# A change to a kernel

A Trainium2 kernel in Tile. Each change is traced through the code before it is run; then its result is given, and at the end why.

## The inputs

From the reference program:

~~~python
kernel_name = 'mk_macaron_d1_jaxref_r4_16e6c2'
_drawn_inputs = setup_inputs
def setup_inputs(seed: int=0):
    np.random.seed(seed)
    _w = jnp.asarray
    def _L0_attn_setup():
        import jax, jax.numpy as jnp
        import numpy as np
        B, T, C = (4, 1024, 256)
        H = 16
        LS = 64
        EPS = 1e-06
        def rmsnorm(x, w):
            xf = x.astype(jnp.float32)
            y = xf * jax.lax.rsqrt(jnp.mean(xf * xf, axis=-1, keepdims=True) + EPS)
            return y.astype(x.dtype) * w
        key = jax.random.key(seed)
        k1, k2, k3 = jax.random.split(key, 3)
        x = jax.random.normal(k1, (B, T, C), dtype=jnp.float32)
        w_qkv = jax.random.normal(k2, (C, 3 * C), dtype=jnp.float32) * (1.0 / np.sqrt(C))
        ln_w = jnp.ones((C,), dtype=jnp.float32)
        w_proj = jax.random.normal(k3, (C, C), dtype=jnp.float32) * (1.0 / np.sqrt(C))
        return {'x': x, 'w_qkv': w_qkv, 'ln_w': ln_w, 'w_proj': w_proj}
    _L0_attn_in = _L0_attn_setup()
    def _L0_ffn_setup():
        import jax, jax.numpy as jnp
        import numpy as np
        B, S, H = (4, 512, 256)
        E, K = (8, 2)
        I_R, I_S = (4 * H, 8 * H)
        CAP_FACTOR = 1.25
        SCALE = 1.0
        key = jax.random.key(seed)
        ks = jax.random.split(key, 9)
        std = 0.02
        return {'x': jax.random.normal(ks[0], (B, S, H), jnp.float32), 'router_w': std * jax.random.normal(ks[1], (E, H), jnp.float32), 'rg': std * jax.random.normal(ks[2], (E, H, I_R), jnp.float32), 'ru': std * jax.random.normal(ks[3], (E, H, I_R), jnp.float32), 'rd': std * jax.random.normal(ks[4], (E, I_R, H), jnp.float32), 'sg': std * jax.random.normal(ks[5], (H, I_S), jnp.float32), 'su': std * jax.random.normal(ks[6], (H, I_S), jnp.float32), 'sd': std * jax.random.normal(ks[7], (I_S, H), jnp.float32)}
    _L0_ffn_in = _L0_ffn_setup()
    _d = {'L0_attn_x': _L0_attn_in['x'], 'L0_attn_w_qkv': _L0_attn_in['w_qkv'], 'L0_attn_ln_w': _L0_attn_in['ln_w'], 'L0_attn_w_proj': _L0_attn_in['w_proj'], 'L0_ffn_router_w': _L0_ffn_in['router_w'], 'L0_ffn_rg': _L0_ffn_in['rg'], 'L0_ffn_ru': _L0_ffn_in['ru'], 'L0_ffn_rd': _L0_ffn_in['rd'], 'L0_ffn_sg': _L0_ffn_in['sg'], 'L0_ffn_su': _L0_ffn_in['su'], 'L0_ffn_sd': _L0_ffn_in['sd']}
    _x0 = _d['L0_attn_x']
    _d['L0_attn_x'] = jax.random.normal(jax.random.fold_in(jax.random.key(seed), 1), (2, 2048, 256), dtype=_x0.dtype)
    del _x0
    return _d
def setup_inputs(seed=0):
    import zlib
    import numpy as np
    out = dict(_drawn_inputs(seed))
    spreads = {'L0_attn_ln_w': (1.0, 0.2)}
    factors = {'L0_ffn_router_w': 3.758, 'L0_ffn_rg': 3.293, 'L0_ffn_ru': 3.254, 'L0_ffn_rd': 3.248}
    for name, (base, spread) in spreads.items():
        noise = np.random.default_rng([zlib.crc32(name.encode()), seed]).standard_normal(out[name].shape)
        drawn = base * np.exp(spread * noise) if base else spread * noise
        out[name] = jnp.asarray(drawn.astype(out[name].dtype))
    for name, factor in factors.items():
        out[name] = (out[name] * factor).astype(out[name].dtype)
    return out
~~~

## The kernel

This version passes the check below.

~~~python
from contextlib import ExitStack, nullcontext
import concourse.bass as bass
import concourse.tile as tile
from concourse import mybir
from concourse._compat import with_exitstack
from concourse.masks import make_identity
F32 = mybir.dt.float32
F32R = mybir.dt.float32r
F16 = mybir.dt.float16
BF16 = mybir.dt.bfloat16
I32 = mybir.dt.int32
U32 = mybir.dt.uint32
AF = mybir.ActivationFunctionType
ALU = mybir.AluOpType
AX = mybir.AxisListType
PSUM = bass.MemoryType.PSUM
DRAM = bass.MemoryType.DRAM
P = 128
H = 256
T = 4096
XW = 260
RT = 10
NB = 8
BT = 512
E = 8
CAP = 640
IR = 1024
IS = 2048
LN_EPS = 1e-5
RMS_EPS = 1.1920929e-07
SUBS = ((0, 384), (384, 256))
TERMS = ((0, 0), (0, 1), (1, 0))
class Ring:
    def __init__(self, pool):
        self.x = [pool.tile([P, 2, RT * P], F32R, name=f"ring{i}") for i in range(2)]
        self.pos = 4
        self.segs = []
    def take(self, n, align=1):
        p = -(-self.pos // align) * align
        self.pos = p + n
        seg = {"p": p, "n": n, "free": False}
        self.segs.append(seg)
        return seg
    def may(self, seg, t):
        q = seg["p"] + t % seg["n"] - RT
        return all(s["free"] for s in self.segs if s is not seg and s["p"] <= q < s["p"] + s["n"])
    def col(self, seg, t):
        return (seg["p"] + t % seg["n"]) % RT * P
    def runs(self, seg, t, nt):
        out = []
        while nt:
            c = self.col(seg, t)
            n = min(nt, RT - c // P)
            out.append((c, n))
            t, nt = t + n, nt - n
        return out
class Net:
    def __init__(self, ctx, tc):
        self.tc = tc
        self.nc = nc = tc.nc
        pool = lambda name, bufs, **k: ctx.enter_context(tc.tile_pool(name=name, bufs=bufs, **k))
        self.cst = pool("cst", 1)
        self.wsh = pool("wsh", 1)
        self.tok = pool("tok", 6)
        self.ring = Ring(pool("xt", 1))
        self.sm = pool("sm", 2)
        self.dr = pool("dr", 1, space=DRAM)
        self.ps_gu = pool("ps_gu", 3, space=PSUM)
        self.pend = None
        self.anchor = None
        c = self.cst
        self.ident = c.tile([P, P], F32, name="ident")
        make_identity(nc, self.ident)
        self.tri = c.tile([P, P], BF16, name="tri")
        nc.gpsimd.memset(self.tri, 1.0)
        nc.gpsimd.affine_select(
            out=self.tri, in_=self.tri, pattern=[[1, P]], compare_op=ALU.is_gt,
            fill=0.0, base=0, channel_multiplier=-1)
        self.ones = c.tile([P, P], BF16, name="ones")
        nc.gpsimd.memset(self.ones, 1.0)
        self.iota8 = c.tile([P, E], F32, name="iota8")
        for e in range(E):
            nc.gpsimd.memset(self.iota8[:, e:e + 1], float(e))
        self.mhalf = c.tile([P, 8], F32, name="mhalf")
        nc.gpsimd.memset(self.mhalf, -0.5)
        self.e1 = c.tile([P, 4], F32, name="e1")
        nc.gpsimd.memset(self.e1, 2.718281828459045)
        tk = c.tile([P, 32], I32, name="tk")
        nc.gpsimd.iota(tk, pattern=[[P, 32]], base=0, channel_multiplier=1)
        self.tokid = c.tile([P, 32], F32, name="tokid")
        nc.vector.tensor_copy(self.tokid, tk)
    def phase(self, name, ntok, nout, nx=1):
        ctx = ExitStack()
        tc = self.tc
        pool = lambda n, bufs, **k: ctx.enter_context(
            tc.tile_pool(name=f"{name}_{n}", bufs=bufs, reuse_waits="tile", **k))
        self.ntok = ntok
        self.hp = pool("hp", 2)
        self.xs = pool("xs", nx)
        self.raw = pool("raw", 2)
        self.at = pool("at", 1)
        self.ps_out = pool("po", nout, space=PSUM)
        self.ps_m = pool("pm", 5 - nout, space=PSUM)
        ctx.callback(lambda: self.defer(None))
        return ctx
    def m1(self, shape, dt, name):
        return self.ps_m.tile(shape, dt, name=name, tag="m")
    def defer(self, f):
        p, self.pend = self.pend, f
        if p is not None:
            p()
    def split(self, hi, lo, src, eng="act"):
        nc = self.nc
        if eng == "act":
            nc.scalar.copy(hi, src)
        else:
            nc.vector.tensor_copy(hi, src)
        nc.vector.tensor_tensor(out=lo, in0=src, in1=hi.bitcast(F32), op=ALU.subtract)
    def load_router(self, router_w):
        nc = self.nc
        r = self.raw.tile([E, H], F32, name="rtr", tag="raw2")
        nc.sync.dma_start(out=r, in_=router_w)
        self.rwt = self.cst.tile([P, 2, P], F32R, name="rwt")
        nc.vector.memset(self.rwt.bitcast(F32), 0.0)
        p = self.m1([P, 2, E], F32, "prt")
        for k in range(2):
            nc.tensor.transpose(p[:, k, :], r[:, k * P:(k + 1) * P], self.ident[:E, :E])
        self.split(self.rwt[:, :, 0:E], self.rwt[:, :, E:2 * E], p)
    def load_shared(self, sg, su, sd):
        nc = self.nc
        w = self.wsh
        self.sgu = w.tile([P, 16, 2, 2, 2, P], F32R, name="sgu")
        self.sdw = w.tile([P, 16, 2, H], F32R, name="sdw")
        for c in range(0, 16, 2):
            r = self.raw.tile([P, 2, 2, 2 * P], F32, name=f"rs{c}", tag="raw")
            for i, s in enumerate((sg, su)):
                nc.sync.dma_start(
                    out=r[:, i], in_=s[:, c * P:(c + 2) * P].rearrange("(k p) f -> p k f", p=P))
            for j in range(2):
                src = r[:, :, :, j * P:(j + 1) * P]
                self.split(self.sgu[:, c + j, 0], self.sgu[:, c + j, 1], src)
            r2 = self.raw.tile([P, 2, H], F32, name=f"rd{c}", tag="raw2")
            nc.sync.dma_start(out=r2, in_=sd[c * P:(c + 2) * P].rearrange("(k p) f -> p k f", p=P))
            self.split(self.sdw[:, c:c + 2, 0], self.sdw[:, c:c + 2, 1], r2)
    def stats(self, x, mv, rstd):
        nc = self.nc
        st = self.sm.tile([P, 6], F32, name="st")
        nc.vector.bn_stats(out=st, in_=x)
        nc.vector.bn_aggr(out=mv, in_=st)
        ve = self.sm.tile([P, 1], F32, name="ve")
        nc.vector.tensor_scalar_add(ve, mv[:, 1:2], LN_EPS)
        nc.gpsimd.tensor_tensor(out=rstd, in0=ve, in1=self.mhalf[:, :1], op=ALU.pow)
    def normalize(self, x, X, mv, rstd):
        self.nc.vector.tensor_scalar(
            out=X, in0=x, scalar1=mv[:, 0:1], scalar2=rstd, op0=ALU.subtract, op1=ALU.mult)
    def transpose_split(self, X, hi, lo):
        p = self.m1([P, 2, P], F32, "ptx")
        for k in range(2):
            self.nc.tensor.transpose(p[:, k, :], X[:, k * P:(k + 1) * P], self.ident)
        self.split(hi, lo, p)
    def to_ring(self, X, seg, t):
        c = self.ring.col(seg, t)
        self.transpose_split(X, *[x[:, :, c:c + P] for x in self.ring.x])
    def front_new(self):
        fb = {"X": [None] * 4, "n": 0}
        fb["mv"] = self.sm.tile([P, 4, 2], F32, name="mv")
        fb["rstd"] = self.sm.tile([P, 4], F32, name="rstd")
        return fb
    def route_init(self, n):
        nc = self.nc
        c = self.cst
        R = {"sc": False, "key": f"scatter{n}"}
        R["run"] = c.tile([P, E], BF16, name=f"run{n}")
        nc.gpsimd.memset(R["run"], 0.0)
        R["xg"] = self.dr.tile([E * CAP, XW], F32, name=f"xg{n}")
        R["acc"] = self.dr.tile([T, H], F32, name=f"acc{n}")
        return R
    def logits(self, fb, t0, nt):
        nc = self.nc
        p = self.m1([P, nt, 2 * E], F32, "pl")
        if nt == 1:
            (c, _), = self.ring.runs(fb["seg"], t0, 1)
            for k in range(2):
                for a in range(2):
                    nc.tensor.matmul(
                        p[:, 0, :], lhsT=self.ring.x[a][:, k, c:c + P], rhs=self.rwt[:, k, 0:2 * E],
                        start=(k == 0 and a == 0), stop=(k == 1 and a == 1))
        else:
            pl = self.m1([P, nt * P], F32, "plt")
            n = 0
            for c, m in self.ring.runs(fb["seg"], t0, nt):
                for k in range(2):
                    for a in range(2):
                        nc.tensor.matmul(
                            pl[:, n:n + m * P], lhsT=self.rwt[:, k, :], rhs=self.ring.x[a][:, k, c:c + m * P],
                            start=(k == 0 and a == 0), stop=(k == 1 and a == 1))
                n += m * P
            lt = self.xs.tile([2 * E, BT], F32, name="lt", bufs=1)[:, :n]
            nc.scalar.copy(lt, pl[:2 * E])
            for t in range(nt):
                nc.tensor.transpose(p[:, t, :], lt[:, t * P:(t + 1) * P], self.ident[:2 * E, :2 * E])
        if t0 == 0:
            fb["L"] = self.sm.tile([P, 4, E], F32, name="L")
        L = fb["L"][:, t0:t0 + nt, :]
        nc.vector.tensor_copy(L, p[:, :, 0:E])
        nc.vector.tensor_tensor(out=L, in0=L, in1=p[:, :, E:2 * E], op=ALU.add)
        yield
    def route(self, R, b, fb):
        nc = self.nc
        sm = self.sm
        mv, rstd = fb["mv"], fb["rstd"]
        js = slice(b * 4, b * 4 + 4)
        rs = sm.tile([P, 4], F32, name="rs")
        nc.vector.tensor_tensor(out=rs, in0=rstd, in1=rstd, op=ALU.mult)
        nc.vector.tensor_tensor(out=rs, in0=rs, in1=mv[:, :, 1], op=ALU.mult)
        nc.vector.tensor_scalar_add(rs, rs, RMS_EPS)
        nc.gpsimd.tensor_tensor(out=rs, in0=rs, in1=self.mhalf[:, :4], op=ALU.pow)
        yield
        L = fb["L"]
        nc.vector.tensor_tensor(out=L, in0=L, in1=rs.unsqueeze(2).to_broadcast([P, 4, E]), op=ALU.mult)
        mx = sm.tile([P, 4, E], F32, name="mx")
        ix = sm.tile([P, 4, E], U32, name="ix")
        for t in range(4):
            nc.vector.max(out=mx[:, t, :], in_=L[:, t, :])
            nc.vector.max_index(out=ix[:, t, :], in_max=mx[:, t, :], in_values=L[:, t, :])
        dl = sm.tile([P, 4], F32, name="dl")
        nc.vector.tensor_tensor(out=dl, in0=mx[:, :, 1], in1=mx[:, :, 0], op=ALU.subtract)
        nc.gpsimd.tensor_tensor(out=dl, in0=self.e1, in1=dl, op=ALU.pow)
        ef = sm.tile([P, 4, 2], F32, name="ef")
        nc.vector.tensor_copy(ef, ix[:, :, 0:2])
        yield
        oh = sm.tile([P, 4, 2, E], F32, name="oh")
        nc.vector.tensor_tensor(
            out=oh, in0=ef.unsqueeze(3).to_broadcast([P, 4, 2, E]),
            in1=self.iota8.unsqueeze(1).unsqueeze(1).to_broadcast([P, 4, 2, E]), op=ALU.is_equal)
        M = sm.tile([P, 4, E], BF16, name="M")
        nc.vector.tensor_tensor(out=M, in0=oh[:, :, 0, :], in1=oh[:, :, 1, :], op=ALU.add)
        C = sm.tile([P, 4, E], BF16, name="C")
        nc.vector.tensor_copy(C[:, 0, :], R["run"])
        for t in range(3):
            nc.vector.tensor_tensor(out=C[:, t + 1, :], in0=C[:, t, :], in1=M[:, t, :], op=ALU.add)
        nc.vector.tensor_tensor(out=R["run"], in0=C[:, 3, :], in1=M[:, 3, :], op=ALU.add)
        yield
        pp = self.m1([P, 4, E], F32, "pp")
        nc.tensor.matmul(pp, lhsT=self.tri, rhs=M, start=True, stop=False)
        nc.tensor.matmul(pp, lhsT=self.ones, rhs=C, start=False, stop=True)
        pk = sm.tile([P, 4, 2, E], F32, name="pk")
        nc.vector.tensor_tensor(
            out=pk, in0=oh, in1=pp.unsqueeze(2).to_broadcast([P, 4, 2, E]), op=ALU.mult)
        pos = sm.tile([P, 4, 2], F32, name="pos")
        nc.vector.tensor_reduce(out=pos, in_=pk, axis=AX.X, op=ALU.add)
        yield
        df = sm.tile([P, 4, 2], F32, name="df")
        nc.vector.scalar_tensor_tensor(
            out=df, in0=ef, scalar=float(CAP), in1=pos, op0=ALU.mult, op1=ALU.add)
        nc.vector.tensor_scalar(
            out=pos, in0=pos, scalar1=float(CAP), scalar2=8192.0, op0=ALU.is_ge, op1=ALU.mult)
        nc.vector.tensor_tensor(out=df, in0=df, in1=pos, op=ALU.add)
        di = sm.tile([P, 4, 2], I32, name="di")
        nc.vector.tensor_copy(di, df)
        w1 = sm.tile([P, 4], F32, name="w1")
        nc.vector.tensor_scalar_add(w1, dl, 1.0)
        nc.vector.reciprocal(w1, w1)
        nc.vector.tensor_scalar_mul(w1, w1, 0.5)
        nc.vector.tensor_tensor(out=dl, in0=dl, in1=w1, op=ALU.mult)
        nc.vector.tensor_tensor(out=w1, in0=w1, in1=dl, op=ALU.subtract)
        yield
        for t in range(4):
            with self.tc.issue_after(self.anchor.ins) if self.anchor else nullcontext():
                self.scatter(R, b, fb, t, di, w1, dl, ef)
            yield
    def scatter(self, R, b, fb, t, di, w1, dl, ef):
        nc = self.nc
        if True:
            X = fb["X"][t]
            for c, v in ((0, self.tokid[:, b * 4 + t:b * 4 + t + 1]), (1, w1[:, t:t + 1]), (2, dl[:, t:t + 1]),
                         (3, ef[:, t, 0:1])):
                nc.gpsimd.tensor_copy(X[:, H + c:H + c + 1], v)
            for k in range(2):
                i = nc.gpsimd.indirect_dma_start(
                    out=R["xg"][:, :],
                    out_offset=bass.IndirectOffsetOnAxis(ap=di[:, t, k:k + 1], axis=0),
                    in_=X, in_offset=None, bounds_check=E * CAP - 1, oob_is_err=False).ins
                if R["sc"]:
                    self.tc.declare_no_dep(i, group=R["key"], reason="each scatter writes rows of its own")
                R["sc"] = True
                self.tc.add_to_no_dep_group(R["key"], i)
    def gate_up(self, wc, runs, h, tanh=False):
        nc = self.nc
        n = sum(m for _, m in runs) * P
        ps = []
        for i in range(2):
            p = self.ps_gu.tile([P, n], F32, name="pgu", tag="gu")
            o = 0
            for c, m in runs:
                j = 0
                for k in range(2):
                    for (w, a) in TERMS:
                        nc.tensor.matmul(
                            p[:, o:o + m * P], lhsT=wc[:, w, i, k, :], rhs=self.ring.x[a][:, k, c:c + m * P],
                            start=(j == 0), stop=(j == 5))
                        j += 1
                o += m * P
            ps.append(p)
            if i == 0:
                s = self.hp.tile([P, BT], F32, name="sl", tag="sl")[:, :n]
                if tanh:
                    nc.scalar.activation(s, p, AF.Tanh, scale=0.5)
                    nc.vector.scalar_tensor_tensor(
                        out=s, in0=s, scalar=1.0, in1=p, op0=ALU.add, op1=ALU.mult)
                else:
                    nc.scalar.activation(s, p, AF.Silu)
                yield
        nc.vector.tensor_tensor(out=s, in0=s, in1=ps[1], op=ALU.mult)
        self.split(h[0], h[1], s)
        yield
    def down(self, outs, nt, h, wd, c, nch):
        nc = self.nc
        for t in range(nt):
            o = outs[t // 2][:, (t % 2) * H:(t % 2 + 1) * H]
            for j, (a, w) in enumerate(TERMS):
                nc.tensor.matmul(
                    o, lhsT=h[a][:, t * P:(t + 1) * P], rhs=wd[:, w, :],
                    start=(c == 0 and j == 0 and t % 2 == 0), stop=(c == nch - 1 and j == 2),
                    skip_group_check=True)
    def hbuf(self):
        hh = self.hp.tile([P, self.ntok], F32R, name="hh")
        hl = self.hp.tile([P, self.ntok], F32R, name="hl")
        return hh, hl
    def res_load(self, src, b):
        res = []
        for i in range(2):
            r = self.tok.tile([P, 2, H], F32, name="xr", bufs=2)
            self.nc.sync.dma_start(
                out=r, in_=src[b * BT + i * 2 * P:b * BT + (i + 1) * 2 * P].rearrange("(t p) f -> p t f", p=P))
            res.append(r)
        return res
    def shared(self, b, seg, src, dst, tanh=False, res=None):
        nc = self.nc
        outs = [self.ps_out.tile([P, BT], F32, name="po", tag="po") for _ in range(2)]
        for c in range(16):
            if c == 2 and res is None:
                res = self.res_load(src, b)
            h = self.hbuf()
            yield from self.gate_up(self.sgu[:, c], self.ring.runs(seg, 0, 4), h, tanh)
            def fin(c=c, h=h):
                self.down(outs, 4, h, self.sdw[:, c], c, 16)
                if c < 15:
                    return
                for i in range(2):
                    nc.vector.scalar_tensor_tensor(
                        out=res[i], in0=outs[i].rearrange("p (t f) -> p t f", f=H), scalar=0.25 if tanh else 0.5,
                        in1=res[i], op0=ALU.mult, op1=ALU.add)
                    nc.sync.dma_start(
                        out=dst[b * BT + i * 2 * P:b * BT + (i + 1) * 2 * P].rearrange("(t p) f -> p t f", p=P),
                        in_=res[i])
            self.defer(fin)
            yield
    def expert_load(self, R, e, hold):
        nc = self.nc
        xe = [None] * 5
        hold["id"] = self.sm.tile([P, 5], I32, name="eid")
        hold["w"] = self.sm.tile([P, 5], F32, name="ew")
        for t in range(7):
            if t < 5:
                xe[t] = self.tok.tile([P, XW], F32, name="y")
                nc.sync.dma_start(out=xe[t], in_=R["xg"][e * CAP + t * P:e * CAP + (t + 1) * P])
            if t == 1:
                hold["seg"] = self.ring.take(5, 5)
            if t >= 2:
                x = xe[t - 2]
                self.to_ring(x, hold["seg"], t - 2)
                w = hold["w"][:, t - 2:t - 1]
                nc.gpsimd.tensor_copy(hold["id"][:, t - 2:t - 1], x[:, H:H + 1])
                nc.vector.tensor_scalar(
                    out=w, in0=x[:, H + 3:H + 4], scalar1=float(e), scalar2=x[:, H + 1:H + 2],
                    op0=ALU.is_equal, op1=ALU.mult)
                nc.vector.tensor_tensor(out=w, in0=w, in1=x[:, H + 2:H + 3], op=ALU.add)
            yield
    def experts(self, R, rg, ru, rd, cur, after):
        nc = self.nc
        for e in range(E):
            seg, ids, wts = cur["seg"], cur["id"], cur["w"]
            outs = [self.ps_out.tile([P, BT], F32, name="po", tag="po") for _ in range(3)]
            cur = {}
            nxt = self.expert_load(R, e + 1, cur) if e < E - 1 else after()
            for c in range(8):
                r = self.raw.tile([P, 2, 2, P], F32, name="re", tag="raw")
                for i, s in enumerate((rg, ru)):
                    nc.sync.dma_start(
                        out=r[:, i], in_=s[e, :, c * P:(c + 1) * P].rearrange("(k p) f -> p k f", p=P))
                r2 = self.raw.tile([P, H], F32, name="re2", tag="raw2")
                nc.sync.dma_start(out=r2, in_=rd[e, c * P:(c + 1) * P])
                wc = self.raw.tile([P, 2, 2, 2, P], F32R, name="wc")
                self.split(wc[:, 0], wc[:, 1], r)
                wd = self.raw.tile([P, 2, H], F32R, name="wd")
                self.split(wd[:, 0], wd[:, 1], r2)
                h = self.hbuf()
                for t0, n in SUBS:
                    hs = [a[:, t0:t0 + n] for a in h]
                    for _ in self.gate_up(wc, self.ring.runs(seg, t0 // P, n // P), hs):
                        pass
                def fin(e=e, c=c, h=h, wd=wd, outs=outs, ids=ids, wts=wts):
                    self.down(outs, 5, h, wd, c, 8)
                    if c < 7:
                        return
                    key = R["key"], e
                    for t in range(5):
                        eo = self.raw.tile([P, H], F32, name="eo", bufs=4)
                        o = outs[t // 2][:, (t % 2) * H:(t % 2 + 1) * H]
                        if t % 2:
                            nc.scalar.activation(eo, o, AF.Copy, scale=wts[:, t:t + 1])
                        else:
                            nc.vector.tensor_scalar_mul(eo, o, wts[:, t:t + 1])
                        i = nc.gpsimd.indirect_dma_start(
                            out=R["acc"][:, :], out_offset=bass.IndirectOffsetOnAxis(ap=ids[:, t:t + 1], axis=0),
                            in_=eo, in_offset=None, bounds_check=T - 1, oob_is_err=False, compute_op=ALU.add).ins
                        if t:
                            self.tc.declare_no_dep(i, group=str(key), reason="an expert's tokens are distinct")
                        self.tc.add_to_no_dep_group(str(key), i)
                self.defer(fin)
                next(nxt, None)
            seg["free"] = True
            for _ in nxt:
                pass
    def attn_init(self, w_qkv, ln_w, w_proj):
        nc = self.nc
        a = self.at
        self.wqkv = a.tile([P, 2, 2, 3 * H], F32R, name="wqkv")
        self.wpr = a.tile([P, 2, 2, H], F32R, name="wpr")
        for k in range(2):
            for c0, n in ((0, 2 * H), (2 * H, H)):
                r = a.tile([P, 2 * H], F32, name="rq", tag="q32")[:, :n]
                nc.sync.dma_start(out=r, in_=w_qkv[k * P:(k + 1) * P, c0:c0 + n])
                self.split(self.wqkv[:, 0, k, c0:c0 + n], self.wqkv[:, 1, k, c0:c0 + n], r)
        wp = w_proj.rearrange("(j r c) f -> r j c f", r=2, c=16)
        for k in range(2):
            r = a.tile([P, H], F32, name="rp", tag="yy")
            for j in range(8):
                nc.sync.dma_start(out=r[j * 16:(j + 1) * 16], in_=wp[k, j])
            self.split(self.wpr[:, 0, k], self.wpr[:, 1, k], r)
        self.lnw = a.tile([P, H], F32, name="lnw")
        nc.sync.dma_start(out=self.lnw, in_=ln_w.unsqueeze(0).to_broadcast([P, H]))
        self.id16 = a.tile([P, P], F16, name="id16")
        nc.vector.tensor_copy(self.id16, self.ident)
        self.mask = a.tile([P, 64], F32, name="mask")
        m2 = a.tile([P, 64], F32, name="m2")
        for m, base in ((self.mask, 0), (m2, -64)):
            nc.gpsimd.memset(m, 0.0)
            nc.gpsimd.affine_select(
                out=m, in_=m, pattern=[[-1, 64]], compare_op=ALU.is_ge, fill=-3.0e38,
                base=base, channel_multiplier=1)
        nc.vector.tensor_copy(self.mask[64:P], m2[64:P])
        self.QS = a.tile([P, 8, 2, 2, 4, 16], F16, name="QS")
        nc.gpsimd.memset(self.QS, 0.0)
        self.V2 = []
        for i in range(2):
            v = a.tile([P, 2, 2, 8, 34], F16, name=f"V2{i}")
            nc.gpsimd.memset(v[:, :, 0, :, 32:33], 1.0)
            nc.gpsimd.memset(v[:, :, 1, :, 32:33], 0.0)
            self.V2.append(v)
    def attn_tile(self, R, j, x2, new_fb):
        nc = self.nc
        a = self.at
        y = self.tok.tile([P, H], F32, name="y")
        nc.sync.dma_start(out=y, in_=R["acc"][j * P:(j + 1) * P])
        yield
        yield
        mv = self.sm.tile([P, 2], F32, name="amv")
        rstd = self.sm.tile([P, 1], F32, name="arstd")
        self.stats(y, mv, rstd)
        yield
        X = a.tile([P, H], F32, name="Xa")
        self.normalize(y, X, mv, rstd)
        yield
        V2 = self.V2[j % 2]
        hi = a.tile([P, 2, P], F32R, name="axh")
        lo = a.tile([P, 2, P], F32R, name="axl")
        self.transpose_split(X, hi, lo)
        yield
        yield
        pqk = self.m1([P, 2, H], F32, "pqk")
        self.project(pqk.rearrange("p a b -> p (a b)"), hi, lo, self.wqkv[:, :, :, 0:2 * H])
        ss = self.sm.tile([P, 2], F32, name="ss")
        qk = a.tile([P, 2, H], F32, name="qk", tag="q32")
        for i in range(2):
            nc.scalar.activation(qk[:, i, :], pqk[:, i, :], AF.Square, accum_out=ss[:, i:i + 1])
        nc.vector.tensor_scalar(
            out=ss, in0=ss, scalar1=1.0 / H, scalar2=1e-6, op0=ALU.mult, op1=ALU.add)
        nc.gpsimd.tensor_tensor(out=ss, in0=ss, in1=self.mhalf[:, :2], op=ALU.pow)
        yield
        yield
        for i in range(2):
            nc.vector.scalar_tensor_tensor(
                out=qk[:, i, :], in0=pqk[:, i, :], scalar=ss[:, i:i + 1], in1=self.lnw,
                op0=ALU.mult, op1=ALU.mult)
        for i in range(2):
            if i == 0:
                for r in range(2):
                    src = qk[:, 0, :].rearrange("p (j r c) -> p j r c", r=2, c=16)[:, :, r, :]
                    src = src.unsqueeze(2).to_broadcast([P, 8, 2, 16])
                    s = self.QS[:, :, r, r]
                    nc.scalar.copy(s[:, :, 0:2, :], src)
                    self.anchor = nc.gpsimd.tensor_tensor(
                        out=s[:, :, 2:4, :], in0=src, in1=s[:, :, 0:2, :], op=ALU.subtract)
            else:
                s = a.tile([P, 16, 4, 16], F16, name="ks")
                src = qk[:, 1, :].rearrange("p (h c) -> p h c", c=16).unsqueeze(2).to_broadcast([P, 16, 2, 16])
                nc.scalar.copy(s[:, :, 0::2, :], src)
                self.anchor = nc.gpsimd.tensor_tensor(
                    out=s[:, :, 1::2, :], in0=src, in1=s[:, :, 0::2, :], op=ALU.subtract)
        QT = a.tile([P, 2, 16, 64], F16, name="QT")
        KT = a.tile([P, 8, P], F16, name="KT")
        for g in range(2):
            nc.sync.dma_start_transpose(
                out=QT[:, g], in_=self.QS[g * 64:(g + 1) * 64].rearrange("p j r s a c -> p (j r s a c)"))
        nc.sync.dma_start_transpose(out=KT, in_=s.rearrange("p h a c -> p (h a c)"))
        yield
        pv = self.m1([P, H], F32, "pv")
        self.project(pv, hi, lo, self.wqkv[:, :, :, 2 * H:])
        vs = a.tile([P, 2, H], F16, name="vs")
        nc.scalar.copy(vs[:, 0, :], pv)
        nc.vector.tensor_tensor(out=vs[:, 1, :], in0=pv, in1=vs[:, 0, :], op=ALU.subtract)
        yield
        S = a.tile([P, 16, 64], F32, name="S")
        for g in range(2):
            p = self.m1([P, 8, 64], F32, "psc")
            for jj in range(8):
                nc.tensor.matmul(
                    p[:, jj, :], lhsT=QT[:, g, 2 * jj:2 * jj + 2, :].rearrange("p r q -> p (r q)"),
                    rhs=KT[:, jj, g * 64:(g + 1) * 64], start=True, stop=True)
            nc.vector.tensor_tensor(
                out=S[:, g * 8:(g + 1) * 8, :], in0=p,
                in1=self.mask.unsqueeze(1).to_broadcast([P, 8, 64]), op=ALU.add)
            yield
        mx = self.sm.tile([P, 16], F32, name="amx")
        nc.vector.tensor_reduce(out=mx, in_=S, axis=AX.X, op=ALU.max)
        self.anchor = nc.gpsimd.tensor_tensor(
            out=S, in0=S, in1=mx.unsqueeze(2).to_broadcast([P, 16, 64]), op=ALU.subtract)
        for g in range(2):
            for d in range(2):
                nc.scalar.copy(
                    V2[d * 64:(d + 1) * 64, g, :, :, 0:32],
                    vs[g * 64:(g + 1) * 64].rearrange("p l (j c) -> p l j c", c=32))
        yield
        nc.scalar.activation(S, S, AF.Exp, scale=0.25)
        yield
        e16 = a.tile([P, 16, 2, 64], F16, name="e16")
        nc.scalar.copy(e16[:, :, 0, :], S)
        self.anchor = nc.gpsimd.tensor_tensor(out=e16[:, :, 1, :], in0=S, in1=e16[:, :, 0, :], op=ALU.subtract)
        ET = a.tile([P, 16, P], F16, name="ET")
        nc.sync.dma_start_transpose(out=ET, in_=e16.rearrange("p h l k -> p (h l k)"))
        yield
        yield
        Y = a.tile([P, 2, 8, 16], F32, name="Y", tag="yy")
        for g in range(2):
            py = self.m1([P, 8, 33], F32, "py")
            for jj in range(8):
                for l in range(2):
                    nc.tensor.matmul(
                        py[:, jj, :], lhsT=ET[:, g * 8 + jj, :], rhs=V2[:, g, l, jj, 0:33], start=(l == 0), stop=(l == 1))
            rc = self.sm.tile([P, 8], F32, name="rc")
            nc.vector.reciprocal(rc, py[:, :, 32])
            for r in range(2):
                sl = slice(r * 64, (r + 1) * 64)
                nc.vector.tensor_tensor(
                    out=Y[sl, g], in0=py[sl, :, r * 16:(r + 1) * 16],
                    in1=rc[sl].unsqueeze(2).to_broadcast([64, 8, 16]), op=ALU.mult)
            yield
        p = self.m1([P, 2, 2, 64], F32, "pyt")
        for g in range(2):
            nc.tensor.transpose(
                p[:, g].rearrange("p r q -> p (r q)"), Y[:, g].rearrange("p j c -> p (j c)"), self.ident)
        yt = [a.tile([P, 2, P], F32R, name=f"yt{i}") for i in range(2)]
        self.split(*[t.rearrange("p r (g q) -> p r g q", q=64) for t in yt], p.rearrange("p g r q -> p r g q"))
        yield
        po = self.m1([P, H], F32, "pao")
        self.project(po, yt[0], yt[1], self.wpr)
        nc.vector.tensor_tensor(out=y, in0=po, in1=y, op=ALU.add)
        nc.sync.dma_start(out=x2[j * P:(j + 1) * P], in_=y)
        yield
        yield from self.front_steps(y, j % 4, new_fb)
    def project(self, ps, hi, lo, w):
        i = 0
        for k in range(2):
            for (x, v) in TERMS:
                self.nc.tensor.matmul(
                    ps, lhsT=(hi, lo)[x][:, k, :], rhs=w[:, v, k, :], start=(i == 0), stop=(i == 5))
                i += 1
    def front_steps(self, y, t, new_fb):
        fb = new_fb(t)
        self.stats(y, fb["mv"][:, t, :], fb["rstd"][:, t:t + 1])
        yield
        X = self.xs.tile([P, XW], F32, name="X")
        fb["X"][t] = X
        self.normalize(y, X[:, :H], fb["mv"][:, t, :], fb["rstd"][:, t:t + 1])
        yield
        while not self.ring.may(fb["seg"], t):
            yield "stall"
        self.to_ring(X, fb["seg"], t)
        fb["n"] += 1
        yield
    def load_tile(self, src, b, t):
        y = self.tok.tile([P, H], F32, name="y")
        self.nc.sync.dma_start(out=y, in_=src[b * BT + t * P:b * BT + (t + 1) * P])
        return y
    def block_front(self, src, b, fb):
        for t in range(4):
            y = self.load_tile(src, b, t)
            yield
            yield from self.front_steps(y, t, lambda t: fb)
class Tiles:
    def __init__(self, make, count, gap):
        self.make, self.count, self.gap = make, count, gap
        self.slot = 0
        self.live = []
        self.extra = []
        self.nxt = 0
    def done(self):
        return self.nxt == self.count and not self.live
    def steps(self):
        if self.slot == self.nxt * self.gap and self.nxt < self.count:
            self.live.append(self.make(self.nxt))
            self.nxt += 1
        for g in list(self.extra):
            r = next(g, "end")
            if r == "end":
                self.extra.remove(g)
            elif r != "stall":
                yield
        for g in list(self.live):
            r = next(g, "end")
            if r == "end":
                self.live.remove(g)
            elif r == "stall":
                return
            yield
        self.slot += 1
def run_slots(tiles, until):
    while not until():
        for _ in tiles.steps():
            pass
def drive(main, tiles, rate):
    credit = 0.0
    side = iter(())
    per = 1.0
    left = 0
    steps = []
    for _ in main:
        credit += 1.0
        for _ in range(2):
            if next(side, "end") == "end":
                break
        if credit >= rate:
            for _ in side:
                pass
            credit -= rate
            if not tiles.done():
                side = tiles.steps()
    for _ in side:
        pass
@with_exitstack
def macaron(ctx, tc, x, w_qkv, ln_w, w_proj, router_w, rg, ru, rd, sg, su, sd, out):
    nc = tc.nc
    x = x.rearrange("b s h -> (b s) h")
    out = out.rearrange("b s h -> (b s) h")
    n = Net(ctx, tc)
    R1 = n.route_init(0)
    R2 = n.route_init(1)
    R2["acc"] = out
    x2 = n.dr.tile([T, H], F32, name="x2")
    fbs = {}
    def new_fb(h, b):
        def get(t):
            if t == 0:
                fb = fbs[(h, b)] = n.front_new()
                if h == 1 and b > NA:
                    fb["seg"] = fbs[(1, NA)]["seg"]
                else:
                    fb["seg"] = n.ring.take(1 if h == 1 and b == NA else 4)
            return fbs[(h, b)]
        return get
    def tail(R, h, b, t):
        fb = fbs[(h, b)]
        if h == 1 and b >= NA:
            yield from n.logits(fb, t, 1)
        elif t == 3:
            yield from n.logits(fb, 0, 4)
        if t == 3:
            yield from n.route(R, b, fbs[(h, b)])
    def tile1(j):
        b, t = divmod(j, 4)
        y = n.load_tile(x, b, t)
        yield
        yield
        yield from n.front_steps(y, t, new_fb(1, b))
        yield from tail(R1, 1, b, t)
    def tile2(j):
        b, t = divmod(j, 4)
        yield from n.attn_tile(R1, j, x2, new_fb(2, b))
        yield from tail(R2, 2, b, t)
    def ready(h, b):
        return lambda: (h, b) in fbs and fbs[(h, b)]["n"] == 4
    def plain_front(src, b, key, align=1, seg=None):
        fb = fbs[key] = n.front_new()
        fb["seg"] = seg or n.ring.take(4, align)
        return n.block_front(src, b, fb)
    def all_shared(key, b, src, dst, **k):
        seg = fbs[key]["seg"]
        yield from n.shared(b, seg, src, dst, **k)
        seg["free"] = True
    def fill(R):
        for e in range(E):
            z = n.raw.tile([P, 5, XW], F32, name="zero")
            nc.gpsimd.memset(z, 0.0)
            nc.vector.tensor_scalar_add(z[:, :, H], n.tokid[:, 0:5], float(T + e * CAP))
            nc.sync.dma_start(out=R["xg"][e * CAP:(e + 1) * CAP].rearrange("(t p) f -> p t f", p=P), in_=z)
            yield
    with n.phase("a", BT, 2, 10):
        n.load_router(router_w)
        tiles = Tiles(tile1, 32, GAP_A)
        run_slots(tiles, ready(1, 0))
        n.load_shared(sg, su, sd)
        for _ in fill(R1):
            pass
        for b in range(NA):
            run_slots(tiles, ready(1, b))
            if b == 2:
                tiles.extra.append(fill(R2))
                for i in range(NA, NB):
                    nc.sync.dma_start(out=R1["acc"][i * BT:(i + 1) * BT], in_=x[i * BT:(i + 1) * BT])
            drive(all_shared((1, b), b, x, R1["acc"]), tiles, RATE_A)
        fbs[(1, NA)]["seg"]["free"] = True
        run_slots(tiles, tiles.done)
        cur = {}
        for _ in n.expert_load(R1, 0, cur):
            pass
    with n.phase("b", CAP, 3):
        n.experts(R1, rg, ru, rd, cur, lambda: plain_front(x, NA, (3, NA), 2))
    with n.phase("c", BT, 2, 6):
        n.attn_init(w_qkv, ln_w, w_proj)
        tiles = Tiles(tile2, 32, GAP_C)
        segs = [n.ring.take(4) for _ in range(NA + 1, NB)]
        for b in range(NA, NB):
            if b < NB - 1:
                nxt = plain_front(x, b + 1, (3, b + 1), seg=segs[b - NA])
            run_slots(tiles, ready(3, b))
            if b < NB - 1:
                tiles.extra.append(nxt)
            drive(all_shared((3, b), b, R1["acc"], R1["acc"], tanh=True), tiles, RATE_C)
        for b in range(8):
            run_slots(tiles, ready(2, b))
            drive(all_shared((2, b), b, x2, R2["acc"], tanh=True), tiles, RATE_C)
        run_slots(tiles, tiles.done)
        cur = {}
        for _ in n.expert_load(R2, 0, cur):
            pass
    with n.phase("d", CAP, 3):
        n.experts(R2, rg, ru, rd, cur, lambda: iter(()))
NA = 5
RATE_A = 1.3
GAP_A = 3
RATE_C = 2.2
GAP_C = 5
_INS = ['L0_attn_x', 'L0_attn_w_qkv', 'L0_attn_ln_w', 'L0_attn_w_proj', 'L0_ffn_router_w', 'L0_ffn_rg',
        'L0_ffn_ru', 'L0_ffn_rd', 'L0_ffn_sg', 'L0_ffn_su', 'L0_ffn_sd']
_OUTS = [((2, 2048, 256), 'float32')]
def kernel(**inputs):
    import numpy as _np
    import concourse.bacc as _bacc
    import concourse.tile as _tile
    from concourse import mybir as _mybir
    from concourse.bass_utils import run_bass_kernel_spmd as _run
    nc = _bacc.Bacc("TRN2", target_bir_lowering=False, num_devices=1)
    arrays, args = {}, []
    for name in _INS:
        a = _np.ascontiguousarray(inputs[name])
        arrays[f"in_{name}_dram"] = a
        args.append(nc.dram_tensor(f"in_{name}_dram", a.shape, _mybir.dt.from_np(a.dtype), kind="ExternalInput").ap())
    for i, (shape, dtype) in enumerate(_OUTS):
        dt = _mybir.dt.from_np(_np.dtype(dtype))
        args.append(nc.dram_tensor(f"out_{i}_dram", shape, dt, kind="ExternalOutput").ap())
    with _tile.TileContext(nc, schedule_with_timeline_sim=True) as tc:
        macaron(tc, *args)
    r = _run(nc, [arrays], core_ids=[0])
    got = tuple(r.results[0][f"out_{i}_dram"] for i in range(len(_OUTS)))
    return got[0]
~~~

## The check

Each version is built for the chip and then run in the instruction-level simulator with its race detector on. The run must end, and the outputs must be finite and agree with the reference within bounds. A version can fail by a data race, a semaphore race, a deadlock, NaN or inf, wrong values, a read of memory that it has not written, or a refusal by the build. The simulator fills memory that was never written with NaN and refuses most reads of bytes that still belong to an earlier tile. Tile gives a tile its slot at its first write; tiles of one tag take their slots in the order in which the code first writes them, while other ready work may be reordered; a deadlock over slots is found when the kernel is built.

## Change 1, to the kernel above

~~~diff
--- before.py
+++ after.py
@@ -18,7 +18,8 @@
 P = 128
 H = 256
 T = 4096
-XW = 260
+XW = 2 * H + 8
+UP = 2048.0
 RT = 10
 NB = 8
 BT = 512
@@ -61,7 +62,7 @@
         pool = lambda name, bufs, **k: ctx.enter_context(tc.tile_pool(name=name, bufs=bufs, **k))
         self.cst = pool("cst", 1)
         self.wsh = pool("wsh", 1)
-        self.tok = pool("tok", 6)
+        self.tok = pool("tok", YB)
         self.ring = Ring(pool("xt", 1))
         self.sm = pool("sm", 2)
         self.dr = pool("dr", 1, space=DRAM)
@@ -148,19 +149,23 @@
         nc.vector.bn_stats(out=st, in_=x)
         nc.vector.bn_aggr(out=mv, in_=st)
         ve = self.sm.tile([P, 1], F32, name="ve")
-        nc.vector.tensor_scalar_add(ve, mv[:, 1:2], LN_EPS)
+        nc.vector.tensor_scalar(
+            out=ve, in0=mv[:, 1:2], scalar1=LN_EPS, scalar2=1.0 / UP ** 2, op0=ALU.add, op1=ALU.mult)
         nc.gpsimd.tensor_tensor(out=rstd, in0=ve, in1=self.mhalf[:, :1], op=ALU.pow)
-    def normalize(self, x, X, mv, rstd):
-        self.nc.vector.tensor_scalar(
-            out=X, in0=x, scalar1=mv[:, 0:1], scalar2=rstd, op0=ALU.subtract, op1=ALU.mult)
-    def transpose_split(self, X, hi, lo):
-        p = self.m1([P, 2, P], F32, "ptx")
-        for k in range(2):
-            self.nc.tensor.transpose(p[:, k, :], X[:, k * P:(k + 1) * P], self.ident)
-        self.split(hi, lo, p)
-    def to_ring(self, X, seg, t):
-        c = self.ring.col(seg, t)
-        self.transpose_split(X, *[x[:, :, c:c + P] for x in self.ring.x])
+    def planes(self, x, xp, mv, rstd):
+        nc = self.nc
+        z = self.tok.tile([P, H], F32, name="z", bufs=2)
+        nc.vector.tensor_scalar(
+            out=z, in0=x, scalar1=mv[:, 0:1], scalar2=rstd, op0=ALU.subtract, op1=ALU.mult)
+        nc.scalar.mul(xp[:, 0:H], z, 1.0 / UP)
+        nc.vector.scalar_tensor_tensor(
+            out=xp[:, H:2 * H], in0=xp[:, 0:H], scalar=-UP, in1=z, op0=ALU.mult, op1=ALU.add)
+        xt = self.tok.tile([P, 4, P], F16, name="xt", bufs=XTB)
+        nc.sync.dma_start_transpose(out=xt, in_=xp[:, 0:2 * H])
+        return xt
+    def spread(self, xt, hi, lo):
+        self.nc.gpsimd.tensor_copy(hi, xt[:, 0:2])
+        self.nc.scalar.mul(lo, xt[:, 2:4], 1.0 / UP)
     def front_new(self):
         fb = {"X": [None] * 4, "n": 0}
         fb["mv"] = self.sm.tile([P, 4, 2], F32, name="mv")
@@ -172,7 +177,7 @@
         R = {"sc": False, "key": f"scatter{n}"}
         R["run"] = c.tile([P, E], BF16, name=f"run{n}")
         nc.gpsimd.memset(R["run"], 0.0)
-        R["xg"] = self.dr.tile([E * CAP, XW], F32, name=f"xg{n}")
+        R["xg"] = self.dr.tile([E * CAP, XW], F16, name=f"xg{n}")
         R["acc"] = self.dr.tile([T, H], F32, name=f"acc{n}")
         return R
     def logits(self, fb, t0, nt):
@@ -195,10 +200,11 @@
                             pl[:, n:n + m * P], lhsT=self.rwt[:, k, :], rhs=self.ring.x[a][:, k, c:c + m * P],
                             start=(k == 0 and a == 0), stop=(k == 1 and a == 1))
                 n += m * P
-            lt = self.xs.tile([2 * E, BT], F32, name="lt", bufs=1)[:, :n]
-            nc.scalar.copy(lt, pl[:2 * E])
-            for t in range(nt):
-                nc.tensor.transpose(p[:, t, :], lt[:, t * P:(t + 1) * P], self.ident[:2 * E, :2 * E])
+            for h in range(0, nt, 2):
+                lt = self.xs.tile([2 * E, 2 * P], F32, name="lt", bufs=1)
+                nc.scalar.copy(lt, pl[:2 * E, h * P:(h + 2) * P])
+                for t in range(2):
+                    nc.tensor.transpose(p[:, h + t, :], lt[:, t * P:(t + 1) * P], self.ident[:2 * E, :2 * E])
         if t0 == 0:
             fb["L"] = self.sm.tile([P, 4, E], F32, name="L")
         L = fb["L"][:, t0:t0 + nt, :]
@@ -213,7 +219,8 @@
         rs = sm.tile([P, 4], F32, name="rs")
         nc.vector.tensor_tensor(out=rs, in0=rstd, in1=rstd, op=ALU.mult)
         nc.vector.tensor_tensor(out=rs, in0=rs, in1=mv[:, :, 1], op=ALU.mult)
-        nc.vector.tensor_scalar_add(rs, rs, RMS_EPS)
+        nc.vector.tensor_scalar(
+            out=rs, in0=rs, scalar1=1.0 / UP ** 2, scalar2=RMS_EPS, op0=ALU.mult, op1=ALU.add)
         nc.gpsimd.tensor_tensor(out=rs, in0=rs, in1=self.mhalf[:, :4], op=ALU.pow)
         yield
         L = fb["L"]
@@ -273,9 +280,10 @@
         nc = self.nc
         if True:
             X = fb["X"][t]
+            tag = X[:, 2 * H:XW].bitcast(F32)
             for c, v in ((0, self.tokid[:, b * 4 + t:b * 4 + t + 1]), (1, w1[:, t:t + 1]), (2, dl[:, t:t + 1]),
                          (3, ef[:, t, 0:1])):
-                nc.gpsimd.tensor_copy(X[:, H + c:H + c + 1], v)
+                nc.gpsimd.tensor_copy(tag[:, c:c + 1], v)
             for k in range(2):
                 i = nc.gpsimd.indirect_dma_start(
                     out=R["xg"][:, :],
@@ -358,24 +366,25 @@
             yield
     def expert_load(self, R, e, hold):
         nc = self.nc
-        xe = [None] * 5
-        hold["id"] = self.sm.tile([P, 5], I32, name="eid")
-        hold["w"] = self.sm.tile([P, 5], F32, name="ew")
-        for t in range(7):
-            if t < 5:
-                xe[t] = self.tok.tile([P, XW], F32, name="y")
-                nc.sync.dma_start(out=xe[t], in_=R["xg"][e * CAP + t * P:e * CAP + (t + 1) * P])
-            if t == 1:
-                hold["seg"] = self.ring.take(5, 5)
-            if t >= 2:
-                x = xe[t - 2]
-                self.to_ring(x, hold["seg"], t - 2)
-                w = hold["w"][:, t - 2:t - 1]
-                nc.gpsimd.tensor_copy(hold["id"][:, t - 2:t - 1], x[:, H:H + 1])
-                nc.vector.tensor_scalar(
-                    out=w, in0=x[:, H + 3:H + 4], scalar1=float(e), scalar2=x[:, H + 1:H + 2],
-                    op0=ALU.is_equal, op1=ALU.mult)
-                nc.vector.tensor_tensor(out=w, in0=w, in1=x[:, H + 2:H + 3], op=ALU.add)
+        rows = R["xg"][e * CAP:(e + 1) * CAP]
+        xt = self.at.tile([P, 4, CAP], F16, name="xe", tag="S")
+        nc.sync.dma_start_transpose(out=xt, in_=rows[:, 0:2 * H])
+        tag = self.sm.tile([P, 5, 8], F16, name="tag")
+        nc.sync.dma_start(out=tag, in_=rows[:, 2 * H:XW].rearrange("(t p) f -> p t f", p=P))
+        yield
+        yield
+        tag = tag.bitcast(F32)
+        ids = hold["id"] = self.sm.tile([P, 5], I32, name="eid")
+        w = hold["w"] = self.sm.tile([P, 5], F32, name="ew")
+        seg = hold["seg"] = self.ring.take(5, 5)
+        nc.gpsimd.tensor_copy(ids, tag[:, :, 0])
+        nc.vector.scalar_tensor_tensor(
+            out=w, in0=tag[:, :, 3], scalar=float(e), in1=tag[:, :, 1], op0=ALU.is_equal, op1=ALU.mult)
+        nc.vector.tensor_tensor(out=w, in0=w, in1=tag[:, :, 2], op=ALU.add)
+        yield
+        for t0, n in SUBS:
+            c = self.ring.col(seg, t0 // P)
+            self.spread(xt[:, :, t0:t0 + n], *[x[:, :, c:c + n] for x in self.ring.x])
             yield
     def experts(self, R, rg, ru, rd, cur, after):
         nc = self.nc
@@ -441,10 +450,8 @@
             self.split(self.wpr[:, 0, k], self.wpr[:, 1, k], r)
         self.lnw = a.tile([P, H], F32, name="lnw")
         nc.sync.dma_start(out=self.lnw, in_=ln_w.unsqueeze(0).to_broadcast([P, H]))
-        self.id16 = a.tile([P, P], F16, name="id16")
-        nc.vector.tensor_copy(self.id16, self.ident)
         self.mask = a.tile([P, 64], F32, name="mask")
-        m2 = a.tile([P, 64], F32, name="m2")
+        m2 = self.sm.tile([P, 64], F32, name="m2", bufs=1)
         for m, base in ((self.mask, 0), (m2, -64)):
             nc.gpsimd.memset(m, 0.0)
             nc.gpsimd.affine_select(
@@ -470,13 +477,14 @@
         rstd = self.sm.tile([P, 1], F32, name="arstd")
         self.stats(y, mv, rstd)
         yield
-        X = a.tile([P, H], F32, name="Xa")
-        self.normalize(y, X, mv, rstd)
+        xt = self.planes(y, a.tile([P, 2 * H], F16, name="xa"), mv, rstd)
+        yield
+        yield
         yield
         V2 = self.V2[j % 2]
-        hi = a.tile([P, 2, P], F32R, name="axh")
-        lo = a.tile([P, 2, P], F32R, name="axl")
-        self.transpose_split(X, hi, lo)
+        hi = a.tile([P, 2, P], F32R, name="axh", tag="th")
+        lo = a.tile([P, 2, P], F32R, name="axl", tag="tl")
+        self.spread(xt, hi, lo)
         yield
         yield
         pqk = self.m1([P, 2, H], F32, "pqk")
@@ -522,7 +530,7 @@
         nc.scalar.copy(vs[:, 0, :], pv)
         nc.vector.tensor_tensor(out=vs[:, 1, :], in0=pv, in1=vs[:, 0, :], op=ALU.subtract)
         yield
-        S = a.tile([P, 16, 64], F32, name="S")
+        S = a.tile([P, 16, 64], F32, name="S", tag="S")
         for g in range(2):
             p = self.m1([P, 8, 64], F32, "psc")
             for jj in range(8):
@@ -567,11 +575,13 @@
                     out=Y[sl, g], in0=py[sl, :, r * 16:(r + 1) * 16],
                     in1=rc[sl].unsqueeze(2).to_broadcast([64, 8, 16]), op=ALU.mult)
             yield
+        y = self.tok.tile([P, H], F32, name="y")
+        nc.sync.dma_start(out=y, in_=R["acc"][j * P:(j + 1) * P])
         p = self.m1([P, 2, 2, 64], F32, "pyt")
         for g in range(2):
             nc.tensor.transpose(
                 p[:, g].rearrange("p r q -> p (r q)"), Y[:, g].rearrange("p j c -> p (j c)"), self.ident)
-        yt = [a.tile([P, 2, P], F32R, name=f"yt{i}") for i in range(2)]
+        yt = [a.tile([P, 2, P], F32R, name=f"y{i}", tag=i) for i in ("th", "tl")]
         self.split(*[t.rearrange("p r (g q) -> p r g q", q=64) for t in yt], p.rearrange("p g r q -> p r g q"))
         yield
         po = self.m1([P, H], F32, "pao")
@@ -591,13 +601,16 @@
         fb = new_fb(t)
         self.stats(y, fb["mv"][:, t, :], fb["rstd"][:, t:t + 1])
         yield
-        X = self.xs.tile([P, XW], F32, name="X")
+        X = self.xs.tile([P, XW], F16, name="X")
         fb["X"][t] = X
-        self.normalize(y, X[:, :H], fb["mv"][:, t, :], fb["rstd"][:, t:t + 1])
+        xt = self.planes(y, X, fb["mv"][:, t, :], fb["rstd"][:, t:t + 1])
+        yield
+        yield
         yield
         while not self.ring.may(fb["seg"], t):
             yield "stall"
-        self.to_ring(X, fb["seg"], t)
+        c = self.ring.col(fb["seg"], t)
+        self.spread(xt, *[x[:, :, c:c + P] for x in self.ring.x])
         fb["n"] += 1
         yield
     def load_tile(self, src, b, t):
@@ -711,9 +724,10 @@
         seg["free"] = True
     def fill(R):
         for e in range(E):
-            z = n.raw.tile([P, 5, XW], F32, name="zero")
+            z = n.raw.tile([P, 5, XW], F16, name="zero")
             nc.gpsimd.memset(z, 0.0)
-            nc.vector.tensor_scalar_add(z[:, :, H], n.tokid[:, 0:5], float(T + e * CAP))
+            nc.vector.tensor_scalar_add(
+                z[:, :, 2 * H:XW].bitcast(F32)[:, :, 0], n.tokid[:, 0:5], float(T + e * CAP))
             nc.sync.dma_start(out=R["xg"][e * CAP:(e + 1) * CAP].rearrange("(t p) f -> p t f", p=P), in_=z)
             yield
     with n.phase("a", BT, 2, 10):
@@ -762,6 +776,8 @@
 GAP_A = 3
 RATE_C = 2.2
 GAP_C = 5
+XTB = 2
+YB = 5
 _INS = ['L0_attn_x', 'L0_attn_w_qkv', 'L0_attn_ln_w', 'L0_attn_w_proj', 'L0_ffn_router_w', 'L0_ffn_rg',
         'L0_ffn_ru', 'L0_ffn_rd', 'L0_ffn_sg', 'L0_ffn_su', 'L0_ffn_sd']
 _OUTS = [((2, 2048, 256), 'float32')]
@@ -780,7 +796,7 @@
     for i, (shape, dtype) in enumerate(_OUTS):
         dt = _mybir.dt.from_np(_np.dtype(dtype))
         args.append(nc.dram_tensor(f"out_{i}_dram", shape, dt, kind="ExternalOutput").ap())
-    with _tile.TileContext(nc, schedule_with_timeline_sim=True) as tc:
+    with _tile.TileContext(nc) as tc:
         macaron(tc, *args)
     r = _run(nc, [arrays], core_ids=[0])
     got = tuple(r.results[0][f"out_{i}_dram"] for i in range(len(_OUTS)))
~~~

### Trace

1. Hunks in order.
- Constants: `XW` 260 → 520, used with F16, so a row stays 1040 bytes; `UP` is new.
- Pool `tok`: bufs 6 → `YB` = 5.
- `stats` scales rstd by `UP`. `planes` (tags `z` 2 bufs, `xt` 2 bufs) and `spread` replace the PE transposes.
- `xg` becomes F16. `lt` is halved. `route` rescales by 1/UP².
- `scatter` writes its tag words through a F32 bitcast.
- `expert_load` uses one DRAM transpose into `at` tag "S" (5120 B) plus an sm tile `tag`.
- `attn_init`: `id16` removed, `m2` moved to `sm`.
- `attn_tile`: two more yields before the spread. `axh`/`axl` and the `yt` pair now share tags "th"/"tl". `S` is tagged. `y` is loaded again.
- `front_steps` gains two yields. `fill` writes F16 rows. The timeline scheduling flag is dropped.

2. Arithmetic. ve = (var+eps)/UP², so rstd is UP times the true value. z is then UP·xn, hi = f16(z/UP), and the second plane is z − UP·hi, at most a few units. `spread` divides that plane by UP. In `route`, rstd²·var/UP² = var/(var+eps), as before. The values agree.

3. Row bytes. `planes` writes elements 0:512 of X, and the four F32 words cover 512:520, so the scatter of X reads only written bytes. `fill` sets all 520 and puts T+e·CAP+row in word 0, at least 4096, which the accumulate's bounds check drops. Low halves of w1 and dl may look like NaN when viewed as F16, but these DMAs do not cast. Whether a checker looks at that view is not shown; left open.

4. Expert load. `xt` is [P,4,640]; planes 0:2 and 2:4 are the k-halves. With `take(5, 5)`, p%10 is 0 or 5, so columns 0..2 and 3..4 of the segment do not wrap. Steps land at c=0 (load), c=2 (ids, w), c=3 and c=4 (spreads). The old expert's ids are last read by the `fin` that runs at c=0's defer, before the new ids two buffers on. Closed.

5. Transposes. All are issued by `nc.sync`, 2-byte data, 128 or 640 rows, destination in SBUF. The Trainium skill's DMA page warns of two transposing streams; only the SP stream exists here. Closed.

6. Space in phase c, per partition, slots rounded up to 32 bytes. wsh 98304, ring 20480, cst 2432. tok: 5120+2048+2048+4096 = 13312. sm: about 3456+256 = 3712. Persistent total: 138240. hp 12288. xs: 6·1056+1024 = 7360. at: wqkv 12288, wpr 4096, q32 2048, yy 1024, lnw 1024, mask 256, QS 4096, V2 4352, xa 1024, th+tl 2048, ks 2048, QT 4096, KT 2048, vs 1024, S 5120, e16 4096, ET 4096 = 54784. Sum 212672. The Trainium skill's SBUF page gives about 208 KiB usable. It fits, narrowly on this count. Phase a comes to roughly 190000 and is clear.

7. Slots of `xt` (2) in phase a. Planes come at some step k and the spread at k+3; the next tile's planes come 3 slots later, with the older tile stepped first. At most two are wanted. A stalled tile returns before younger ones move. Closed.

8. Tags "th"/"tl" in pool `at`, bufs 1. Steps of `attn_tile`, counting yields from 0:
- s0 load, s2 stats, s3 planes, s4 and s5 empty.
- s6 `self.spread(xt, hi, lo)`, s8 pqk, s10 QS/QT/KT, s11 pv.
- s12, s13 S; s14 max; s15 exp; s16 e16.
- s18, s19 Y; s20 `yt` split; s21 `po`.

`GAP_C` = 5, so tile j+1 runs five slots behind, and `for g in list(self.live)` steps older tiles first.

9. Overlap by hand for tiles 0, 1 and 2. axh(0) is held from slot 6 to 11. axh(1) is first written at slot 11, after tile 0's pv, and held to 16. axh(2) is first written at slot 16, after tile 1's pv, and its last reader is `self.project(pv, hi, lo, self.wqkv[:, :, :, 2 * H:])` at its s11, slot 21. But yt(0) is written at slot 20. So the "th" order is axh(0), axh(1), axh(2), yt(0), and yt(0) needs the one slot that axh(2) holds until pv(2) has read it.

10. Is that a mere delay? pv(2) is traced after yt(0), but other ready work may be reordered, so pv(2) could run early if nothing ties it to yt(0). What pv(2) needs: hi and lo of tile 2, which are ready, and a PSUM tile from `m1`, tag "m", in `ps_m` with 5−2 = 3 slots.

11. Order of tag "m" at slots 20 and 21. Slot 20, tile 0: pyt(0). Slot 21, tile 0 first: `po = self.m1([P, H], F32, "pao")`, whose first write is `self.project(po, yt[0], yt[1], self.wpr)`. Tile 1 is at s16 and takes no "m". Tile 2 then takes pv(2). Tiles of one tag are first written in code order, so pv(2) may not be first written before po(0).

12. The circle. po(0) needs yt(0). yt(0) needs the release of axh(2). That release needs pv(2)'s matmuls. pv(2)'s first write comes after po(0)'s in the "m" order. A free third PSUM slot does not help, since the order itself binds. "tl" has the same shape.

13. Could a stall shift the offset? The stall is only in `front_steps`, at s26 or later, and the `return` freezes every younger tile together. Tile 0 is at s21 with no older tile. Tile 2 therefore stays exactly ten slots behind. `drive` rates change only the interleaving with the main stream, not the order inside a slot. Later j repeat it, up to j = 29.

14. Did the earlier form avoid it? There `axh`/`axl` and `yt0`/`yt1` each had slots of their own, so yt(0) never waited for a younger tile's hi/lo. The sharing is what adds the edge from pv(2) to yt(0).

15. Other shared tags. "S" has one tile per attention tile, from s12 to s16, and tile j+1's starts at slot 17 of tile j's count; the expert's `xe` comes after all tiles. `y` is now loaded again at s20 with a fresh slot; the first `y` ends at planes. Neither closes a circle.

16. Weighing. Arithmetic, row layout and space hold, the last narrowly. The fault met first is the slot cycle on "th"/"tl" together with the "m" order, present on every schedule that keeps tag order and found while phase c is built, before any value or NaN question can arise. A deadlock at build is the forecast.

Verdict before the run: it deadlocks (chance of passing: 7 in 100).

### Result

The version deadlocked.

~~~text
DeadlockException: Deadlock detected!
Tile y_10803 (needed by I-10804, InstDMACopy from kernel.py::618) is waiting for a slot of tag 'y' (without tag= or offset=, a tile's tag is its name) of pool 'tok' (bufs=5); all of that tag's slots are held by y_10244, y_10268, y_10440, y_10514, y_10538.
Tile yth_10249 (needed by I-10251, InstTensorCopy from kernel.py::116) is waiting for a slot of tag 'th' of pool 'c_at' (bufs=1); all of that tag's slots are held by axh_10034.
If the tiles on a line above must be live at the same time, raise bufs= for their tag or give some of them another tag.
  line 799, in kernel: with _tile.TileContext(nc) as tc:
~~~

## Trying a fix

Steps 8 to 12 of the trace hold the deciding circle: `yth_10249` is the `yt` tile waiting in `c_at` for tag 'th', and `axh_10034` is the younger tile's `axh` that holds its one buffer. The five held 'y' slots, wanted by `y_10803`, are likely the backlog behind it.

~~~diff
--- before.py
+++ after.py
@@ -582,5 +582,5 @@
             nc.tensor.transpose(
                 p[:, g].rearrange("p r q -> p (r q)"), Y[:, g].rearrange("p j c -> p (j c)"), self.ident)
-        yt = [a.tile([P, 2, P], F32R, name=f"y{i}", tag=i) for i in ("th", "tl")]
+        yt = [a.tile([P, 2, P], F32R, name=f"yt_{i}", tag=i) for i in ("yy", "vs")]
         self.split(*[t.rearrange("p r (g q) -> p r g q", q=64) for t in yt], p.rearrange("p g r q -> p r g q"))
         yield
~~~

`Y` is last read by the transposes just before the split, and the next tile's `Y` comes at slot 23. For tag 'vs', the next tile's reader is at slot 19, the split at 20, `po` at 21, and only then the second next tile's `vs`. So each holder ends in code before its successor starts. All are 1024 bytes, so the margin stays. A later wait on `xt` or 'y' under ring stalls, or wrong values, may still be hidden. Chance of passing: 66 in 100.

The patched version produced NaN or inf.

~~~text
NonfiniteError: zero_343 has 12 nonfinite elements, 0.003605769230769231%
~~~

### A second try, on top of the first

The first fault is gone; one that it hid now shows. `zero_343` is a `z` of `fill`, an F16 tile of 128 x 5 x 520 = 332800 elements, in which the F32 number T + e*CAP + row is stored. From 8192 up, each integer step adds 0x400 to the low half, which is 0x7C00 or 0xFC00, an F16 infinity, for every 32nd value. For e = 6 the numbers run from 7936 to 8575; 384 are at least 8192, and 384/32 is the reported 12. The F16 typing of rows set this off, and step 3 left it open. `w1` and `dl` can do the same in `X` and `xg`. One repair is F32 tiles and row moves, with F16 views only of the planes: two finite F16 values form a finite F32, since its exponent field stays at or below 0xF7.

~~~diff
--- before.py
+++ after.py
@@ -19,5 +19,5 @@
 H = 256
 T = 4096
-XW = 2 * H + 8
+XW = H + 4
 UP = 2048.0
 RT = 10
@@ -178,5 +178,5 @@
         R["run"] = c.tile([P, E], BF16, name=f"run{n}")
         nc.gpsimd.memset(R["run"], 0.0)
-        R["xg"] = self.dr.tile([E * CAP, XW], F16, name=f"xg{n}")
+        R["xg"] = self.dr.tile([E * CAP, XW], F32, name=f"xg{n}")
         R["acc"] = self.dr.tile([T, H], F32, name=f"acc{n}")
         return R
@@ -281,5 +281,5 @@
         if True:
             X = fb["X"][t]
-            tag = X[:, 2 * H:XW].bitcast(F32)
+            tag = X[:, H:XW]
             for c, v in ((0, self.tokid[:, b * 4 + t:b * 4 + t + 1]), (1, w1[:, t:t + 1]), (2, dl[:, t:t + 1]),
                          (3, ef[:, t, 0:1])):
@@ -369,10 +369,9 @@
         rows = R["xg"][e * CAP:(e + 1) * CAP]
         xt = self.at.tile([P, 4, CAP], F16, name="xe", tag="S")
-        nc.sync.dma_start_transpose(out=xt, in_=rows[:, 0:2 * H])
-        tag = self.sm.tile([P, 5, 8], F16, name="tag")
-        nc.sync.dma_start(out=tag, in_=rows[:, 2 * H:XW].rearrange("(t p) f -> p t f", p=P))
-        yield
-        yield
-        tag = tag.bitcast(F32)
+        nc.sync.dma_start_transpose(out=xt, in_=rows[:, 0:H].bitcast(F16))
+        tag = self.sm.tile([P, 5, 4], F32, name="tag")
+        nc.sync.dma_start(out=tag, in_=rows[:, H:XW].rearrange("(t p) f -> p t f", p=P))
+        yield
+        yield
         ids = hold["id"] = self.sm.tile([P, 5], I32, name="eid")
         w = hold["w"] = self.sm.tile([P, 5], F32, name="ew")
@@ -602,7 +601,7 @@
         self.stats(y, fb["mv"][:, t, :], fb["rstd"][:, t:t + 1])
         yield
-        X = self.xs.tile([P, XW], F16, name="X")
+        X = self.xs.tile([P, XW], F32, name="X")
         fb["X"][t] = X
-        xt = self.planes(y, X, fb["mv"][:, t, :], fb["rstd"][:, t:t + 1])
+        xt = self.planes(y, X[:, 0:H].bitcast(F16), fb["mv"][:, t, :], fb["rstd"][:, t:t + 1])
         yield
         yield
@@ -725,8 +724,7 @@
     def fill(R):
         for e in range(E):
-            z = n.raw.tile([P, 5, XW], F16, name="zero")
+            z = n.raw.tile([P, 5, XW], F32, name="zero")
             nc.gpsimd.memset(z, 0.0)
-            nc.vector.tensor_scalar_add(
-                z[:, :, 2 * H:XW].bitcast(F32)[:, :, 0], n.tokid[:, 0:5], float(T + e * CAP))
+            nc.vector.tensor_scalar_add(z[:, :, H], n.tokid[:, 0:5], float(T + e * CAP))
             nc.sync.dma_start(out=R["xg"][e * CAP:(e + 1) * CAP].rearrange("(t p) f -> p t f", p=P), in_=z)
             yield
~~~

Rows keep their 1040 bytes and the tag words their place, so space and slots do not change. Every tag word is now seen as F32 and every plane is finite in either view. The new risk is the F16 view of a F32 row slice in DRAM, given to the transposing DMA, whose steps must double. Beyond this point a value fault or a race could still show. The finite-view argument covers all the tag carriers, so a pass is more likely than not. Chance of passing: 76 in 100.

The patched version passed the check.

The runs confirm that `yt` on "yy" and "vs" removes the deadlock, and that F32 rows end the NaN report; the patched version was not run on a chip. The first patch takes away the circle itself. The second moves the same bytes under another type, so it only quiets the check. The first forecast's count is 32 bytes short, since `cst` takes 2464 bytes. Whether `w1` or `dl` alone would have failed is untested.

## Why change 1 failed

The check's rule that tiles of one tag are first written in code order decides the deadlock: here the holder's last reader must follow, by that order on "m", work that needs the waiting tile. The message prints the wait on 'th' and its holder; the link through "m" follows from the code. Separate slots for `yt` kept the kernel clear of it.

The second rule comes from the run's second message: a value is judged in the type in which it is read, so finite F32 words moved as F16 can read as infinities. The old F32 rows prevented that. The DMAs only copy those bytes, and the words are read back as F32, so no value was wrong.

On a chip. The build stops while the instructions are being ordered, so no program exists and nothing reaches a chip.

The trace in hindsight. Steps 8 to 12 decided it: the step count, then the order on "th" against "m".
- Step 3 left the F16 view open; it was the second fault, and it showed first in the row number that `fill` stores, before `w1` and `dl`.
- Step 4, "planes 0:2 and 2:4 are the k-halves": 0:2 is the high part and 2:4 the low part, each with both k-halves.
- Step 5, "128 or 640 rows": the two `QT` transposes read `self.QS[g * 64:(g + 1) * 64]`, which is 64 rows each. 64 is also a multiple of 16, so the step's conclusion stands.
- Step 6, "cst 2432": the padded tiles give 2464, so the persistent total is 138272, the sum 212704 and the margin 32 bytes smaller. It still fits.

Step 7 covered `xt` in phase a only. Step 15 did not foresee the reported shortage of `y`; with `YB` still 5, the patched version builds, so that wait was a consequence.

To carry over. When two tiles in interleaved generators are given one tag with one buffer, lay out each tile's first write and last read by slot for neighbouring iterations, then check whether the last reader is ordered, through another shared tag or through data, behind work that needs the waiting tile.
